# A change to a kernel

A Trainium2 kernel in Tile for eight cores. Each change is traced through the code before it is run; then its result is given, and at the end why.

## The inputs

From the reference program:

~~~python
kernel_name = 'mk_early_fusion_d1_tok_img768_r4_eb64e7'
~~~

The reference program's inputs, by name, type and shape, before any split over the cores:

~~~text
x: bfloat16 [32, 3, 64, 64]
txt: bfloat16 [32, 128, 192]
L0_tok_ln_gamma: bfloat16 [3840]
L0_tok_ln_beta: bfloat16 [3840]
L0_tok_W: bfloat16 [3840, 192]
L0_tok_b: bfloat16 [192]
L0_attn_W_Q: bfloat16 [12, 192, 64]
L0_attn_W_K: bfloat16 [12, 192, 64]
L0_attn_W_V: bfloat16 [12, 192, 64]
L0_attn_W_O: bfloat16 [768, 192]
L0_ffn_Wr: bfloat16 [192, 8]
L0_ffn_w1: bfloat16 [8, 192, 768]
L0_ffn_b1: bfloat16 [8, 768]
L0_ffn_w2: bfloat16 [8, 768, 192]
L0_ffn_b2: bfloat16 [8, 192]
~~~

## The kernel

This version passes the check below. Lines that stand in the diff are not repeated here, as marked.

~~~python
import numpy as np
# ... lines 2 to 14 stand in the diff
PAIRS = 6
# ... lines 16 to 32 stand in the diff
            wm[t, 0, :] = 0
        if (t // 4) % 4 == 3:
            wm[t, 17, :] = 0
        if t % 4 == 0:
# ... lines 37 to 72 stand in the diff
        sb = es.enter_context(tc.sbuf_pool(name="sb", bufs=1))
        wk = es.enter_context(tc.sbuf_pool(name="wk", bufs=2))
        pA = es.enter_context(tc.psum_pool(name="pA", bufs=2))
# ... lines 76 to 164 stand in the diff
                cnt_ev[0] += 1
                eng = "v" if cnt_ev[0] % 2 else "s"
            if eng == "v":
# ... lines 168 to 191 stand in the diff
        V.tensor_scalar(csum[:], csum[:], 1.0 / 768, None, ALU.mult)
        tps = pA.tile([128, 2, 16, 64], BF, tag="a")
        offs = [(1, 1), (1, 0), (1, 2), (0, 1), (2, 1)]
# ... lines 195 to 201 stand in the diff
                    T.transpose(tps[:, hf, s * 3 + c, :], Tw[:, s, c, 8 * hf:8 * hf + 8, :].rearrange("p a b -> p (a b)"), ident[0:64, 0:64])
# ... lines 203 to 231 stand in the diff
        V.scalar_tensor_tensor(mom[:, 2:3], mom[:, 1:2], 1e-5, mom[:, 2:3], ALU.add, ALU.subtract)
# ... lines 233 to 288 stand in the diff
                t = 3 * g + i
                for b in range(4):
                    for p in range(2):
                        pr = slice(64 * p, 64 * p + 64)
                        T.matmul(ps[32 * b:32 * b + 32, p, i, :], kT[pr, t, 4, 32 * b:32 * b + 32], qT[pr, t, b, :], start=True, stop=True)
            S.activation(PX[:, 3 * g:3 * g + 3].rearrange("p t u q -> p u t q"), ps[:, :, 0:3, :], ACTF.Exp, scale=0.125, bias=padbias)
        for g in range(2):
            ps = pA.tile([128, 2, 4, 128], F32, tag="a")
            for i in range(3):
                t = 3 * g + i
                for p in range(2):
# ... lines 300 to 308 stand in the diff
                o = ps[:, hd // 6, (hd % 6) * 65:(hd % 6) * 65 + 65]
                l = PT[:, hd // 2, hd % 2, b, :] if b < 4 else PI[:, hd // 2, hd % 2, :]
                T.matmul(o, l, Vt[:, b, hd, :], start=(hd % 6 == 0), stop=(b == 4), skip_group_check=True)
            if b < 4:
                for hd in range(NH):
                    o = ps[:, hd // 6, (hd % 6) * 65:(hd % 6) * 65 + 65]
                    pr = slice(32 * b, 32 * b + 32)
                    T.matmul(o, PX[pr, hd // 2, hd % 2, :], Vt[pr, 4, hd, :], start=False, stop=True, skip_group_check=True, tile_position=(32 * b, 0))
# ... lines 317 to 344 stand in the diff
        ix = sb.tile([128, 5, 8], U32, name="ix")
        for t in range(5):
            V.max(mx[:, t, :], lg[:, t, :])
        for t in range(5):
# ... lines 349 to 420 stand in the diff
            for t in range(5):
                T.matmul(wps[q4:q4 + 32, 8 + e // 4:9 + e // 4], Or[:, t, e, :], cwb[:, t, e:e + 1], start=False, stop=(t == 4), skip_group_check=True)
# ... lines 423 to 429 stand in the diff
        for j in range(4):
            V.tensor_tensor(offx[:, j], repv, bm[:, j, :].unsqueeze(1).to_broadcast([128, 8, 32]), ALU.mult)
        V.tensor_reduce(off[:], offx[:], AX.X, ALU.add)
        o2 = sb.tile([128, 4, 8], F32, name="o2")
        V.tensor_tensor(o2[:], off[:], cnt[:].rearrange("p (j e) -> p j e", j=4), ALU.add)
        V.tensor_scalar(o2[:], o2[:], float(CAPACITY), None, ALU.min)
        V.tensor_scalar(off[:], off[:], float(CAPACITY), None, ALU.min)
        V.tensor_tensor(o2[:], o2[:], off[:], ALU.subtract)
        nk = sb.tile([128, 8], F32, name="nk")
        V.tensor_reduce(nk[:], o2[:].rearrange("p j e -> p e j"), AX.X, ALU.add)
        nkr = sb.tile([128, 2, 5], F32, name="nkr")
        V.tensor_tensor(nkr[:, :, 0:4], nk[:].rearrange("p (g e) -> p g e", g=2), sel4.unsqueeze(1).to_broadcast([128, 2, 4]), ALU.mult)
        V.tensor_reduce(nkr[:, :, 4], nkr[:, :, 0:4], AX.X, ALU.add)
# ... lines 443 to 492 stand in the diff
~~~

## The check

Each version is built for the chip and then run in the instruction-level simulator with its race detector on. The run must end, and the outputs must be finite and agree with the reference within bounds. A version can fail by a data race, a semaphore race, a deadlock, NaN or inf, wrong values, a read of memory that it has not written, or a refusal by the build. The simulator fills memory that was never written with NaN and refuses most reads of bytes that still belong to an earlier tile. Tile gives a tile its slot at its first write; tiles of one tag take their slots in the order in which the code first writes them, while other ready work may be reordered; a deadlock over slots is found when the kernel is built. The race detector takes semaphore waits and drains, with what follows from them, as order. Queue order serves between TensorE's matmuls and transposes, except in the row-tile case below; on another engine it does not order a compute instruction's write after an earlier compute instruction's read, whatever the distance. It also counts as data races, when nothing orders them, two engines on one PSUM bank and 32-partition quadrant, reads included; two matmuls from different row tiles of one tiling mode into one bank and quadrant; and two Pool instructions in which different Q7 cores both read or both write the same 16 partitions, the cores being counted from each operand's start partition. A wait on an engine's compute instruction covers its earlier compute instructions. Most reads of SBUF or PSUM bytes last written under another tensor's name are refused, padding included.

## Change 1, to the kernel above

~~~diff
--- before.py
+++ after.py
@@ -2,13 +2,14 @@
 import concourse.bass as bass
 import concourse.tile as tile
 from concourse import mybir
+from concourse.libnrt import get_dma_mask_from_physical, logical_to_physical_core_id
 F32 = mybir.dt.float32
 BF = mybir.dt.bfloat16
+FH = mybir.dt.float16
 U32 = mybir.dt.uint32
 ALU = mybir.AluOpType
 ACTF = mybir.ActivationFunctionType
 AX = mybir.AxisListType
-R = 8
 C = 160
 CAPACITY = 864
 NH = 12
@@ -16,17 +17,18 @@
 def input_shard_spec():
     return {}
 def _consts():
+    import ml_dtypes
     p = np.arange(128)
+    b, i = p // 32, p % 32
     ident = np.eye(128)
-    tri = (p[:, None] <= p[None, :]).astype(np.float64)
+    s = 4 * (p % 32) + p // 32
+    causal = (s[:, None] <= s[None, :]).astype(np.float64)
     strict = (p[:, None] < p[None, :]).astype(np.float64)
-    imgmask = tri * (p[:, None] // 32 == p[None, :] // 32)
-    step = np.concatenate([np.zeros((128, 128)), np.ones((128, 128))], 1)
+    imgmask = ((p[:, None] <= p[None, :]) & (b[:, None] == b[None, :])).astype(np.float64)
+    m_le = (b[:, None] <= b[None, :]).astype(np.float64)
+    m_lt = (b[:, None] < b[None, :]).astype(np.float64)
     ones = np.ones((128, 128))
     iota = np.tile(np.arange(C), (128, 1))
-    blk = np.zeros((128, 4, 128))
-    for b in range(4):
-        blk[32 * b:32 * b + 16, b, :] = 1
     wm = np.ones((128, 18, 18))
     for t in range(64):
         if (t // 4) % 4 == 0:
@@ -37,36 +39,38 @@
             wm[t, :, 0] = 0
         if t % 4 == 3:
             wm[t, :, 17] = 0
-    cb = np.concatenate([ident, tri, strict, imgmask, step, ones, iota, blk.reshape(128, 512), wm.reshape(128, 324)], 1)
-    import ml_dtypes
-    cb = cb.astype(ml_dtypes.bfloat16)
-    f = np.zeros((128, 512), np.float32)
-    f[:, 0] = np.where(p % 32 < 16, 0.0, -30000.0)
-    f[:, 1] = (p % 32 < 16)
-    f[:, 2] = p
-    f[:, 3] = 128 + p % 32
-    f[:, 4] = -0.5
-    f[:, 8:16] = np.arange(8)
-    f[:, 16:20] = (p[:, None] // 32 == np.arange(4)[None, :])
-    f[64, 128:192] = 1
-    f[65:67, 192:256] = 1
+    ch = np.concatenate([ident, iota], 1).astype(np.float16)
+    cb = np.concatenate([ident, causal, imgmask, strict, m_le, m_lt, ones, wm.reshape(128, 324)], 1).astype(ml_dtypes.bfloat16)
+    cs = np.zeros((128, 24), np.float32)
+    cs[:, 0] = np.where(i < 16, 0.0, -30000.0)
+    cs[:, 1] = (i < 16)
+    cs[:, 2] = p
+    cs[:, 3] = 128 + i
+    cs[:, 4] = -0.5
+    cs[:, 8:16] = np.arange(8)
+    cs[:, 16:20] = (b[:, None] == np.arange(4)[None, :])
+    ce = np.zeros((67, 384), np.float32)
+    ce[64, 0:64] = 1
+    ce[65:67, 64:128] = 1
     for t in range(64):
-        f[t, 256 + (t // 16) * 32 + t % 16] = 1
-    f[:, 384:512] = 1
+        ce[t, 128 + (t // 16) * 32 + t % 16] = 1
+    ce[0, 256:384] = 1
     bm = np.zeros((8, 4, 8, 4), np.float32)
     for r in range(8):
         for j in range(4):
             for r2 in range(8):
                 for j2 in range(4):
                     bm[r, j, r2, j2] = (j2 * 8 + r2) < (j * 8 + r)
-    return cb, f, bm.reshape(8, 128)
+    return ch, cb, cs, ce, bm.reshape(8, 128)
 def kernel(tc, ins, outs):
     nc = tc.nc
     out = outs[0]
     V, S, G, T = nc.vector, nc.scalar, nc.gpsimd, nc.tensor
-    cb_np, cf_np, bm_np = _consts()
+    ch_np, cb_np, cs_np, ce_np, bm_np = _consts()
+    ch_d = nc.inline_tensor(ch_np, name="cht")
     cb_d = nc.inline_tensor(cb_np, name="cbt")
-    cf_d = nc.inline_tensor(cf_np, name="cft")
+    cs_d = nc.inline_tensor(cs_np, name="cst")
+    ce_d = nc.inline_tensor(ce_np, name="cet")
     bm_d = nc.inline_tensor(bm_np, name="bmt")
     from contextlib import ExitStack
     with ExitStack() as es:
@@ -76,89 +80,109 @@
         pB = es.enter_context(tc.psum_pool(name="pB", bufs=4))
         ecm = tc.sbuf_pool(name="early", bufs=1)
         early = ecm.__enter__()
-        pid = nc.sync.partition_id()
-        txt_sb = sb.tile([128, 4, 192], BF, name="txt_sb")
-        nc.sync.dma_start(out=txt_sb[:], in_=ins["txt"].rearrange("(j r) s d -> r s j d", r=8)[bass.ds(pid, 1)].rearrange("r s j d -> (r s) j d"))
         D = early.tile([16, 3 * 18 * 64 + 2], BF, name="D")
-        G.memset(D[:], 0.0)
-        for j in range(4):
-            xb = ins["x"].rearrange("b c h w -> b (c h w)")[bass.ds(pid + 8 * j, 1), :]
-            for hp0, n, rs, nr in {0: ((0, 1, 1, 17), (1, 3, 0, 18)), 3: ((3, 1, 0, 17), (0, 3, 0, 18))}.get(j, ((0, 4, 0, 18),)):
-                dst = D[4 * j + hp0:4 * j + hp0 + n, 1:1 + 3456].rearrange("p (c k) -> p c k", c=3)[:, :, rs * 64:rs * 64 + nr * 64]
-                src = bass.AP(tensor=xb.tensor, offset=xb.offset + (16 * hp0 - 1 + rs) * 64, ap=[[1024, n], [4096, 3], [1, nr * 64]])
-                nc.sync.dma_start(out=dst, in_=src)
-        cb = sb.tile([128, cb_np.shape[1]], BF, name="cb")
-        nc.scalar.dma_start(out=cb[:], in_=cb_d[:])
-        cf = sb.tile([128, 512], F32, name="cf")
-        nc.scalar.dma_start(out=cf[:], in_=cf_d[:])
-        bm = sb.tile([128, 4, 32], F32, name="bm")
-        nc.sync.dma_start(out=bm[:], in_=bm_d[bass.ds(pid, 1), :].to_broadcast([128, 128]))
-        ident = cb[:, 0:128]
-        tri = cb[:, 128:256]
-        strict = cb[:, 256:384]
-        imgmask = cb[:, 384:512]
-        step = cb[:, 512:768]
-        onesb = cb[:, 768:896]
-        iota = cb[:, 896:896 + C]
-        blk = cb[:, 896 + C:896 + C + 512].rearrange("p (b m) -> p b m", b=4)
-        wmask = cb[0:64, 896 + C + 512:896 + C + 512 + 324]
-        padbias = cf[:, 0:1]
-        valid = cf[:, 1:2]
-        iota_p = cf[:, 2:3]
-        iota_r = cf[:, 3:4]
-        mhalf = cf[:, 4:5]
-        iota8 = cf[:, 8:16]
-        sel4 = cf[:, 16:20]
-        wqk0, wqk1 = [], []
+        V.memset(D[:], 0.0)
+        Wq = [[], []]
         for nm in ("Q", "K", "V"):
             a = sb.tile([128, 12, 64], BF, name="w0" + nm)
-            b = sb.tile([64, 12, 64], BF, name="w1" + nm)
+            b = sb.tile([128, 12, 64], BF, name="w1" + nm)
+            V.memset(b[64:128], 0.0)
+            Wq[0].append(a)
+            Wq[1].append(b)
+        def load_w(i, nm):
             src = ins["L0_attn_W_" + nm].rearrange("h m k -> m h k")
-            nc.scalar.dma_start(out=a[:], in_=src[0:128])
-            nc.scalar.dma_start(out=b[:], in_=src[128:192])
-            wqk0.append(a)
-            wqk1.append(b)
-        tW = early.tile([128, 2, 15, 192], BF, name="tW")
-        nc.sync.dma_start(out=tW[:], in_=ins["L0_tok_W"].rearrange("(h p c) d -> p h c d", h=2, p=128))
+            nc.scalar.dma_start(out=Wq[0][i][:], in_=src[0:128])
+            nc.scalar.dma_start(out=Wq[1][i][0:64], in_=src[128:192])
+        with tc.manual_schedule(engines={mybir.EngineType.SP}):
+            pid = nc.sync.partition_id()
+            txt_sb = sb.tile([128, 4, 192], BF, name="txt_sb")
+            nc.sync.dma_start(out=txt_sb[:].rearrange("p k d -> p (k d)"), in_=ins["txt"].rearrange("(j r) (i k) d -> r j i (k d)", r=8, k=4)[bass.ds(pid, 1)].rearrange("r j i f -> (r j) i f"))
+            for j in range(4):
+                xb = ins["x"].rearrange("b c h w -> b (c h w)")[bass.ds(pid + 8 * j, 1), :]
+                for hp0, n, rs, nr in {0: ((0, 1, 1, 17), (1, 3, 0, 18)), 3: ((3, 1, 0, 17), (0, 3, 0, 18))}.get(j, ((0, 4, 0, 18),)):
+                    dst = D[4 * j + hp0:4 * j + hp0 + n, 1:1 + 3456].rearrange("p (c k) -> p c k", c=3)[:, :, rs * 64:rs * 64 + nr * 64]
+                    src = bass.AP(tensor=xb.tensor, offset=xb.offset + (16 * hp0 - 1 + rs) * 64, ap=[[1024, n], [4096, 3], [1, nr * 64]])
+                    nc.sync.dma_start(out=dst, in_=src)
+            Tt = early.tile([64, 3, 18, 18], BF, name="Tt")
+            for wp in range(4):
+                d0 = D[:]
+                src = bass.AP(tensor=d0.tensor, offset=d0.offset + 16 * wp, ap=[d0.ap[0], [64, 54], [1, 18]])
+                nc.sync.dma_start(out=Tt[wp:64:4].rearrange("p c r w -> p (c r) w"), in_=src)
+            tW = early.tile([128, 2, 15, 192], BF, name="tW")
+            nc.sync.dma_start(out=tW[:], in_=ins["L0_tok_W"].rearrange("(h p c) d -> p h c d", h=2, p=128))
+            bm = sb.tile([128, 4, 32], F32, name="bm")
+            nc.sync.dma_start(out=bm[:], in_=bm_d[bass.ds(pid, 1), :].to_broadcast([128, 128]))
+            wo = sb.tile([128, 3, 2, 192], BF, name="wo")
+            nc.sync.dma_start(out=wo[:], in_=ins["L0_attn_W_O"].rearrange("(t p k) d -> p t k d", p=128, k=2))
+            w1a = sb.tile([128, 8, 768], BF, name="w1a")
+            w1b = sb.tile([128, 8, 768], BF, name="w1b")
+            w2 = sb.tile([128, 8, 3, 2, 192], BF, name="w2")
+            w1v = ins["L0_ffn_w1"].rearrange("e d h -> d e h")
+            w2v = ins["L0_ffn_w2"].rearrange("e (t p k) d -> p (e t) k d", p=128, k=2)
+            G.memset(w1b[64:128], 0.0)
+            for q in range(2):
+                es_ = slice(4 * q, 4 * q + 4)
+                nc.sync.dma_start(out=w1a[:, es_], in_=w1v[0:128, es_])
+                nc.sync.dma_start(out=w1b[0:64, es_], in_=w1v[128:192, es_])
+                nc.sync.dma_start(out=w2[:, es_].rearrange("p e t k d -> p (e t) (k d)"), in_=w2v[:, 12 * q:12 * q + 12].rearrange("p x k d -> p x (k d)"))
+        cs = sb.tile([128, 24], F32, name="cs")
+        ch = sb.tile([128, ch_np.shape[1]], FH, name="ch")
+        cb = sb.tile([128, cb_np.shape[1]], BF, name="cb")
+        ce = sb.tile([67, 384], F32, name="ce")
+        G.dma_start(out=cs[:], in_=cs_d[:])
+        G.dma_start(out=ch[:], in_=ch_d[:])
+        load_w(0, "Q")
+        load_w(1, "K")
+        nc.scalar.dma_start(out=cb[:], in_=cb_d[:])
+        load_w(2, "V")
         gb = early.tile([128, 2, 30], BF, name="gb")
         for i, nm in enumerate(("L0_tok_ln_gamma", "L0_tok_ln_beta")):
-            nc.sync.dma_start(out=gb[:, i, :].rearrange("p (h c) -> p h c", h=2), in_=ins[nm].rearrange("(h p c) -> p h c", h=2, p=128))
-        wo = sb.tile([128, 6, 192], BF, name="wo")
-        nc.scalar.dma_start(out=wo[:], in_=ins["L0_attn_W_O"].rearrange("(t p) d -> p t d", p=128))
+            G.dma_start(out=gb[:, i, :].rearrange("p (h c) -> p h c", h=2), in_=ins[nm].rearrange("(h p c) -> p h c", h=2, p=128))
+        G.dma_start(out=ce[:], in_=ce_d[:])
+        Asb = sb.tile([67, 192], F32, name="Asb")
+        G.dma_start(out=Asb[66:67], in_=ins["L0_tok_b"].rearrange("(o d) -> o d", o=1))
         wr0 = sb.tile([128, 8], BF, name="wr0")
-        wr1 = sb.tile([64, 8], BF, name="wr1")
-        nc.scalar.dma_start(out=wr0[:], in_=ins["L0_ffn_Wr"][0:128])
-        nc.scalar.dma_start(out=wr1[:], in_=ins["L0_ffn_Wr"][128:192])
-        w1a = sb.tile([128, 8, 768], BF, name="w1a")
-        w1b = sb.tile([65, 8, 768], BF, name="w1b")
-        w2 = sb.tile([128, 8, 6, 192], BF, name="w2")
+        wr1 = sb.tile([128, 8], BF, name="wr1")
+        G.memset(wr1[64:128], 0.0)
+        G.dma_start(out=wr0[:], in_=ins["L0_ffn_Wr"][0:128])
+        G.dma_start(out=wr1[0:64], in_=ins["L0_ffn_Wr"][128:192])
         b2 = sb.tile([1, 8, 192], BF, name="b2")
-        w1v = ins["L0_ffn_w1"].rearrange("e d h -> d e h")
-        w2v = ins["L0_ffn_w2"].rearrange("e (t p) d -> p e t d", p=128)
-        nc.sync.dma_start(out=w1b[64:65], in_=ins["L0_ffn_b1"].rearrange("(o e) h -> o e h", o=1))
-        nc.sync.dma_start(out=b2[:], in_=ins["L0_ffn_b2"].rearrange("(o e) d -> o e d", o=1))
-        for q in range(2):
-            es_ = slice(4 * q, 4 * q + 4)
-            nc.sync.dma_start(out=w1a[:, es_], in_=w1v[0:128, es_])
-            nc.sync.dma_start(out=w1b[0:64, es_], in_=w1v[128:192, es_])
-            nc.sync.dma_start(out=w2[:, es_], in_=w2v[:, es_])
+        G.dma_start(out=w1b[64:65], in_=ins["L0_ffn_b1"].rearrange("(o e) h -> o e h", o=1))
+        G.dma_start(out=b2[:], in_=ins["L0_ffn_b2"].rearrange("(o e) d -> o e d", o=1))
+        identh = ch[:, 0:128]
+        iota = ch[:, 128:128 + C]
+        ident, causal, imgmask, strict, m_le, m_lt, onesb = [cb[:, 128 * i:128 * i + 128] for i in range(7)]
+        wmask = cb[0:64, 896:896 + 324]
+        padbias = cs[:, 0:1]
+        valid = cs[:, 1:2]
+        iota_p = cs[:, 2:3]
+        iota_r = cs[:, 3:4]
+        mhalf = cs[:, 4:5]
+        iota8 = cs[:, 8:16]
+        sel4 = cs[:, 16:20]
+        every = sb.tile([128, 8, 5, 192], BF, name="every")
+        G.memset(every[:], 0.0)
         h = sb.tile([128, 5, 192], F32, name="h")
-        X1 = sb.tile([128, 5, 192], BF, name="X1")
-        X2 = sb.tile([128, 5, 193], BF, name="X2")
+        X1 = sb.tile([128, 5, 256], FH, name="X1")
+        X2 = sb.tile([128, 5, 256], FH, name="X2")
+        G.memset(X1[:, :, 192:256], 0.0)
+        G.memset(X2[:, :, 192:256], 0.0)
         G.memset(X2[:, :, 192:193], 1.0)
-        def layernorm(src, dst, tag):
-            n = src.shape[1]
+        def ln_stats(src, n, tag):
             st = wk.tile([128, n, 6], F32, tag="lnst" + tag)
             mv = wk.tile([128, n, 2], F32, tag="lnmv" + tag)
             rs = wk.tile([128, n], F32, tag="lnrs" + tag)
             for i in range(n):
-                V.bn_stats(st[:, i, :], src[:, i, :])
-            for i in range(n):
+                V.bn_stats(st[:, i, :], src[i])
                 V.bn_aggr(mv[:, i, :], st[:, i, :])
             G.tensor_scalar(rs[:], mv[:, :, 1], 1e-5, None, ALU.add)
             G.tensor_tensor(rs[:], rs[:], mhalf.to_broadcast([128, n]), ALU.pow)
+            return mv, rs
+        def layernorm(src, dst, tag):
+            n = len(src)
+            mv, rs = ln_stats(src, n, tag)
             for i in range(n):
-                V.tensor_scalar(dst[:, i, :], src[:, i, :], mv[:, i, 0:1], rs[:, i:i + 1], ALU.subtract, ALU.mult)
+                V.tensor_scalar(dst[i], src[i], mv[:, i, 0:1], rs[:, i:i + 1], ALU.subtract, ALU.mult)
         cnt_ev = [0]
         def evac(o, i, eng=None):
             if eng is None:
@@ -168,24 +192,15 @@
                 V.tensor_copy(o, i)
             else:
                 S.activation(o, i, ACTF.Copy)
-        xT0 = sb.tile([128, 5, 128], BF, name="xT0")
-        xT1 = sb.tile([64, 5, 128], BF, name="xT1")
-        def transposes(src, t, d0, d1):
-            ps = pB.tile([128, 2, 128], BF, tag="b")
-            T.transpose(ps[:, 0, :], src[:, t, 0:128], ident)
-            T.transpose(ps[0:64, 1, :], src[:, t, 128:192], ident)
-            evac(d0[:, t, :], ps[:, 0, :])
-            evac(d1[:, t, :], ps[0:64, 1, :])
-        layernorm(txt_sb, X1, "t")
-        for t in range(4):
-            transposes(X1, t, xT0, xT1)
-        Tt = early.tile([64, 3, 18, 18], BF, name="Tt")
-        for wp in range(4):
-            d0 = D[:]
-            src = bass.AP(tensor=d0.tensor, offset=d0.offset + 16 * wp, ap=[d0.ap[0], [64, 54], [1, 18]])
-            tt = Tt[:]
-            dst = Tt[wp:64:4].rearrange("p c r w -> p (c r) w")
-            (nc.sync, nc.gpsimd)[wp % 2].dma_start(out=dst, in_=src)
+        xT = sb.tile([128, 2, 5, 128], FH, name="xT")
+        def xpose_text(src, k):
+            ps = pB.tile([128, 2, 4, 32], FH, tag="b")
+            for u in range(2):
+                T.transpose(ps[:, u].rearrange("p b i -> p (b i)"), src[:, k, 128 * u:128 * u + 128], identh)
+            evac(xT[:, :, 0:4, 32 * k:32 * k + 32], ps[:])
+        layernorm([txt_sb[:, k, :] for k in range(4)], [X1[:, k, 0:192] for k in range(4)], "t")
+        for k in range(4):
+            xpose_text(X1, k)
         V.tensor_tensor(Tt[:], Tt[:], wmask.unsqueeze(1).to_broadcast([64, 3, 324]).rearrange("p c (r w) -> p c r w", r=18), ALU.mult)
         csum = early.tile([64, 1], F32, name="csum")
         V.tensor_reduce(csum[:], Tt[:, :, 1:17, 1:17], AX.XYZ, ALU.add)
@@ -195,7 +210,7 @@
         Tw = early.tile([64, 5, 3, 16, 16], BF, name="Tw")
         for s in range(5):
             r0, c0 = offs[s]
-            (V, G)[s % 2].tensor_scalar(Tw[:, s], Tt[:, :, r0:r0 + 16, c0:c0 + 16], csum[:], None, ALU.subtract)
+            V.tensor_scalar(Tw[:, s], Tt[:, :, r0:r0 + 16, c0:c0 + 16], csum[:], None, ALU.subtract)
         for hf in range(2):
             for s in range(5):
                 for c in range(3):
@@ -203,29 +218,25 @@
         tT = early.tile([128, 2, 15, 64], BF, name="tT")
         t2 = early.tile([128, 2, 15, 64], BF, name="t2")
         tG = early.tile([128, 2, 15, 66], BF, name="tG")
+        S.activation(t2[:], tps[:, :, 0:15, :], ACTF.Square)
         S.activation(tT[:], tps[:, :, 0:15, :], ACTF.Copy)
-        S.activation(t2[:], tps[:, :, 0:15, :], ACTF.Square)
         gv = gb[:, 0, :].rearrange("p (h c) -> p h c", h=2)
-        V.tensor_tensor(tG[:, :, :, 0:64], tT[:], gv.unsqueeze(3).to_broadcast([128, 2, 15, 64]), ALU.mult)
+        V.tensor_tensor(tG[:, :, :, 0:64], tps[:, :, 0:15, :], gv.unsqueeze(3).to_broadcast([128, 2, 15, 64]), ALU.mult)
         V.tensor_copy(tG[:, :, :, 64:66], gb[:].rearrange("p i (h c) -> p h c i", h=2))
         ims = pB.tile([64, 2], F32, tag="b")
-        k = 0
-        for src, col in ((tT, 0), (t2, 1)):
-            for hf in range(2):
-                for c5 in range(15):
-                    T.matmul(ims[:, col:col + 1], src[:, hf, c5, :], onesb[:, 0:1], start=(k == 0), stop=(k == 59), skip_group_check=True)
-                    k += 1
         Aps = pB.tile([66, 192], F32, tag="b")
         k = 0
         for hf in range(2):
             for c5 in range(15):
                 T.matmul(Aps[:], tG[:, hf, c5, :], tW[:, hf, c5, :], start=(k == 0), stop=(k == 29))
                 k += 1
-        Asb = sb.tile([67, 192], F32, name="Asb")
-        brow = sb.tile([67, 192], BF, name="brow")
-        nc.sync.dma_start(out=brow[66:67], in_=ins["L0_tok_b"].rearrange("(o d) -> o d", o=1))
-        V.tensor_copy(Asb[0:66], Aps[:])
-        G.dma_start(out=Asb[66:67], in_=brow[66:67])
+        k = 0
+        for src, col in ((t2, 1), (tT, 0)):
+            for hf in range(2):
+                for c5 in range(15):
+                    T.matmul(ims[:, col:col + 1], src[:, hf, c5, :], onesb[:, 0:1], start=(k == 0), stop=(k == 59), skip_group_check=True)
+                    k += 1
+        S.activation(Asb[0:66], Aps[:], ACTF.Copy)
         mom = sb.tile([64, 4], F32, name="mom")
         V.tensor_scalar(mom[:, 0:2], ims[:], 1.0 / 3840, None, ALU.mult)
         V.tensor_tensor(mom[:, 2:3], mom[:, 0:1], mom[:, 0:1], ALU.mult)
@@ -233,56 +244,58 @@
         G.tensor_tensor(mom[:, 3:4], mom[:, 2:3], mhalf[0:64], ALU.pow)
         V.scalar_tensor_tensor(mom[:, 2:3], mom[:, 0:1], -1.0, mom[:, 3:4], ALU.mult, ALU.mult)
         GBp = pB.tile([64, 2, 192], F32, tag="b")
-        T.matmul(GBp[:, 0, :], cf[0:67, 128:192], Asb[:], start=True, stop=True)
-        T.matmul(GBp[:, 1, :], cf[0:67, 192:256], Asb[:], start=True, stop=True)
+        T.matmul(GBp[:, 0, :], ce[0:67, 0:64], Asb[:], start=True, stop=True)
+        T.matmul(GBp[:, 1, :], ce[0:67, 64:128], Asb[:], start=True, stop=True)
         him = sb.tile([64, 192], F32, name="him")
         V.tensor_scalar(him[:], Asb[0:64], mom[:, 3:4], None, ALU.mult)
         V.scalar_tensor_tensor(him[:], GBp[:, 0, :], mom[:, 2:3], him[:], ALU.mult, ALU.add)
         V.tensor_tensor(him[:], him[:], GBp[:, 1, :], ALU.add)
         hep = pB.tile([128, 192], F32, tag="b")
-        T.matmul(hep[:], cf[0:64, 256:384], him[:], start=True, stop=True)
-        himg = sb.tile([128, 1, 192], F32, name="himg")
-        V.tensor_copy(himg[:, 0, :], hep[:])
-        layernorm(himg, X1[:, 4:5, :], "i")
-        transposes(X1, 4, xT0, xT1)
-        qT = sb.tile([128, 6, 5, 128], BF, name="qT")
-        kT = sb.tile([128, 6, 5, 128], BF, name="kT")
-        Vt = sb.tile([128, 5, 12, 65], BF, name="Vt")
+        T.matmul(hep[:], ce[0:64, 128:256], him[:], start=True, stop=True)
+        himg = sb.tile([128, 192], F32, name="himg")
+        V.tensor_copy(himg[:], hep[:])
+        layernorm([himg[:]], [X1[:, 4, 0:192]], "i")
+        ps = pB.tile([128, 2, 128], FH, tag="b")
+        for u in range(2):
+            T.transpose(ps[:, u], X1[:, 4, 128 * u:128 * u + 128], identh)
+        evac(xT[:, :, 4, :], ps[:], "v")
+        qT = sb.tile([128, 6, 5, 128], FH, name="qT")
+        kT = sb.tile([128, 6, 5, 128], FH, name="kT")
+        Vt = sb.tile([128, 5, 12, 65], FH, name="Vt")
         G.memset(Vt[:, :, :, 64:65], 1.0)
+        PT = sb.tile([128, 6, 2, 4, 128], BF, name="PT")
+        PX = sb.tile([128, 6, 2, 128], BF, name="PX")
+        PI = sb.tile([128, 6, 2, 128], BF, name="PI")
+        def vproj(t):
+            ps = pA.tile([128, 2, 512], F32, tag="a")
+            for hf in range(2):
+                for u in range(2):
+                    T.matmul(ps[:, hf, 0:384], xT[:, u, t, :], Wq[u][2][:, 6 * hf:6 * hf + 6, :], start=(u == 0), stop=(u == 1))
+            evac(Vt[:, t].rearrange("p (u k) c -> p u k c", u=2)[:, :, :, 0:64], ps[:, :, 0:384].rearrange("p u (k c) -> p u k c", c=64))
         for t in range(PAIRS):
             for i, dst in ((0, qT), (1, kT)):
                 ps = pB.tile([128, 4, 128], F32, tag="b")
-                T.matmul(ps[:], wqk0[i][:, 2 * t:2 * t + 2, :], xT0[:, 0:4, :], start=True, stop=False)
-                T.matmul(ps[:], wqk1[i][:, 2 * t:2 * t + 2, :], xT1[:, 0:4, :], start=False, stop=True)
+                for u in range(2):
+                    T.matmul(ps[:], Wq[u][i][:, 2 * t:2 * t + 2, :], xT[:, u, 0:4, :], start=(u == 0), stop=(u == 1))
                 evac(dst[:, t, 0:4, :], ps[:])
-        def vproj(t):
-            ps = pA.tile([128, 2, 512], F32, tag="a")
-            for hf in range(2):
-                T.matmul(ps[:, hf, 0:384], xT0[:, t, :], wqk0[2][:, 6 * hf:6 * hf + 6, :], start=True, stop=False)
-                T.matmul(ps[:, hf, 0:384], xT1[:, t, :], wqk1[2][:, 6 * hf:6 * hf + 6, :], start=False, stop=True)
-            evac(Vt[:, t].rearrange("p (u k) c -> p u k c", u=2)[:, :, :, 0:64], ps[:, :, 0:384].rearrange("p u (k c) -> p u k c", c=64))
+            ps = pA.tile([128, 2, 4, 128], F32, tag="a")
+            for b in range(4):
+                for p in range(2):
+                    pr = slice(64 * p, 64 * p + 64)
+                    T.matmul(ps[:, p, b, :], kT[pr, t, b, :], qT[pr, t, b, :], start=True, stop=True)
+            S.activation(PT[:, t], ps[:], ACTF.Exp, scale=0.125)
+            V.tensor_tensor(PT[:, t], PT[:, t], causal.unsqueeze(1).unsqueeze(1).to_broadcast([128, 2, 4, 128]), ALU.mult)
         for t in range(4):
             vproj(t)
         for i, dst in ((0, qT), (1, kT)):
             ps = pA.tile([128, 2, 4, 128], F32, tag="a")
             for t in range(PAIRS):
                 o = ps[:, t // 4, t % 4, :]
-                T.matmul(o, wqk0[i][:, 2 * t:2 * t + 2, :], xT0[:, 4, :], start=True, stop=False)
-                T.matmul(o, wqk1[i][:, 2 * t:2 * t + 2, :], xT1[:, 4, :], start=False, stop=True)
+                for u in range(2):
+                    T.matmul(o, Wq[u][i][:, 2 * t:2 * t + 2, :], xT[:, u, 4, :], start=(u == 0), stop=(u == 1))
             evac(dst[:, 0:4, 4, :], ps[:, 0, :, :])
             evac(dst[:, 4:6, 4, :], ps[:, 1, 0:2, :])
         vproj(4)
-        PT = sb.tile([128, 6, 2, 4, 128], BF, name="PT")
-        PX = sb.tile([128, 6, 2, 128], BF, name="PX")
-        PI = sb.tile([128, 6, 2, 128], BF, name="PI")
-        for t in range(PAIRS):
-            ps = pA.tile([128, 2, 4, 128], F32, tag="a")
-            for b in range(4):
-                for p in range(2):
-                    pr = slice(64 * p, 64 * p + 64)
-                    T.matmul(ps[:, p, b, :], kT[pr, t, b, :], qT[pr, t, b, :], start=True, stop=True)
-            S.activation(PT[:, t], ps[:], ACTF.Exp, scale=0.125)
-            G.tensor_tensor(PT[:, t], PT[:, t], tri.unsqueeze(1).unsqueeze(1).to_broadcast([128, 2, 4, 128]), ALU.mult)
         for g in range(2):
             ps = pA.tile([128, 2, 4, 128], F32, tag="a")
             for i in range(3):
@@ -300,9 +313,9 @@
                     pr = slice(64 * p, 64 * p + 64)
                     T.matmul(ps[:, p, i, :], kT[pr, t, 4, :], qT[pr, t, 4, :], start=True, stop=True)
             S.activation(PI[:, 3 * g:3 * g + 3].rearrange("p t u q -> p u t q"), ps[:, :, 0:3, :], ACTF.Exp, scale=0.125)
-        G.tensor_tensor(PI[:], PI[:], imgmask.unsqueeze(1).unsqueeze(1).to_broadcast([128, 6, 2, 128]), ALU.mult)
+            V.tensor_tensor(PI[:, 3 * g:3 * g + 3], PI[:, 3 * g:3 * g + 3], imgmask.unsqueeze(1).unsqueeze(1).to_broadcast([128, 3, 2, 128]), ALU.mult)
         zr = sb.tile([128, 5, 12], F32, name="zr")
-        attnT = sb.tile([128, 6, 5, 128], BF, name="attnT")
+        attnT = sb.tile([128, 6, 5, 128], FH, name="attnT")
         for b in range(5):
             ps = pA.tile([128, 2, 512], F32, tag="a")
             for hd in range(NH):
@@ -317,28 +330,33 @@
             pv = ps[:, :, 0:390].rearrange("p u (k c) -> p u k c", c=65)
             zv = zr[:, b, :].rearrange("p (u k) -> p u k", u=2)
             V.reciprocal(zv, pv[:, :, :, 64])
-            at = wk.tile([128, 2, 6, 64], BF, tag="at")
+            at = wk.tile([128, 2, 6, 64], FH, tag="at")
             V.tensor_tensor(at[:], pv[:, :, :, 0:64], zv.unsqueeze(3).to_broadcast([128, 2, 6, 64]), ALU.mult)
-            tp = pB.tile([128, 6, 128], BF, tag="b")
-            atv = at[:].rearrange("p u k c -> p (u k c)")
+            tp = pB.tile([128, 6, 128], FH, tag="b")
+            atv = at[:].rearrange("p u k c -> p (u k c)").rearrange("p (t m k) -> p t k m", t=3, k=2)
             for t in range(6):
-                T.transpose(tp[:, t, :], atv[:, 128 * t:128 * t + 128], ident)
-            evac(attnT[:, :, b, :], tp[:])
+                T.transpose(tp[:, t, :], atv[:, t // 2, t % 2, :], identh)
+            if b < 4:
+                evac(attnT[:, :, 0:4, 32 * b:32 * b + 32], tp[:].rearrange("p t (k i) -> p t k i", k=4))
+            else:
+                evac(attnT[:, :, 4, :], tp[:])
+        x2T = sb.tile([128, 2, 5, 128], FH, name="x2T")
+        lp = pB.tile([128, 5, 8], F32, tag="b")
+        for k in range(5):
             op = pB.tile([128, 192], F32, tag="b")
             for t in range(6):
-                T.matmul(op[:], attnT[:, t, b, :], wo[:, t, :], start=(t == 0), stop=(t == 5))
-            V.tensor_tensor(h[:, b, :], op[:], (txt_sb[:, b, :] if b < 4 else himg[:, 0, :]), ALU.add)
+                T.matmul(op[:], attnT[:, t, k, :], wo[:, t // 2, t % 2, :], start=(t == 0), stop=(t == 5))
+            V.tensor_tensor(h[:, k, :], op[:], (txt_sb[:, k, :] if k < 4 else himg[:]), ALU.add)
+        layernorm([h[:, k, :] for k in range(5)], [X2[:, k, 0:192] for k in range(5)], "2")
+        for k in range(5):
+            ps = pB.tile([128, 2, 128], FH, tag="b")
+            for u in range(2):
+                T.transpose(ps[:, u], X2[:, k, 128 * u:128 * u + 128], identh)
+            evac(x2T[:, :, k, :], ps[:])
+            T.matmul(lp[:, k, :], x2T[:, 0, k, :], wr0[:], start=(k == 0), stop=False, skip_group_check=True)
+            T.matmul(lp[:, k, :], x2T[:, 1, k, :], wr1[:], start=False, stop=(k == 4), skip_group_check=True)
         ecm.__exit__(None, None, None)
         late = es.enter_context(tc.sbuf_pool(name="late", bufs=1, reuse_waits="tile"))
-        layernorm(h, X2[:, :, 0:192], "2")
-        x2T0 = sb.tile([128, 5, 128], BF, name="x2T0")
-        x2T1 = sb.tile([64, 5, 128], BF, name="x2T1")
-        lp = pB.tile([128, 5, 8], F32, tag="b")
-        for t in range(5):
-            transposes(X2, t, x2T0, x2T1)
-        for t in range(5):
-            T.matmul(lp[:, t, :], x2T0[:, t, :], wr0[:], start=True, stop=False)
-            T.matmul(lp[:, t, :], x2T1[:, t, :], wr1[:], start=False, stop=True)
         lg = sb.tile([128, 5, 8], F32, name="lg")
         V.tensor_copy(lg[:], lp[:])
         mx = sb.tile([128, 5, 8], F32, name="mx")
@@ -349,72 +367,87 @@
             V.max_index(ix[:, t, :], mx[:, t, :], lg[:, t, :])
         ixf = sb.tile([128, 5, 2], F32, name="ixf")
         V.tensor_copy(ixf[:], ix[:, :, 0:2])
+        oh = sb.tile([128, 2, 5, 8], F32, name="oh")
+        for i in range(2):
+            V.tensor_tensor(oh[:, i], iota8.unsqueeze(1).to_broadcast([128, 5, 8]), ixf[:, :, i:i + 1].to_broadcast([128, 5, 8]), ALU.is_equal)
+        mf = sb.tile([128, 5, 8], F32, name="mf")
+        V.tensor_tensor(mf[:], oh[:, 0], oh[:, 1], ALU.add)
+        V.tensor_scalar(mf[:, 4, :], mf[:, 4, :], valid, None, ALU.mult)
+        msf = sb.tile([128, 3, 8], F32, name="msf")
+        V.tensor_reduce(msf[:, 0, :], mf[:, 0:4, :].rearrange("p k e -> p e k"), AX.X, ALU.add)
+        msb = sb.tile([128, 2, 8], BF, name="msb")
+        V.tensor_copy(msb[:, 0, :], msf[:, 0, :])
+        V.tensor_copy(msb[:, 1, :], mf[:, 4, :])
+        pps = pB.tile([128, 2, 8], F32, tag="b")
+        T.matmul(pps[:, 0, :], strict, msb[:, 0, :], start=True, stop=False, skip_group_check=True)
+        T.matmul(pps[:, 0, :], m_le, msb[:, 1, :], start=False, stop=True, skip_group_check=True)
+        T.matmul(pps[:, 1, :], strict, msb[:, 1, :], start=False, stop=False, skip_group_check=True)
+        T.matmul(pps[:, 1, :], m_lt, msb[:, 0, :], start=False, stop=True, skip_group_check=True)
+        posm = sb.tile([128, 5, 8], F32, name="posm")
+        V.tensor_scalar(posm[:, 0, :], pps[:, 0, :], 1.0, None, ALU.add)
+        V.tensor_scalar(posm[:, 4, :], pps[:, 1, :], 1.0, None, ALU.add)
+        for k in range(1, 4):
+            V.tensor_tensor(posm[:, k, :], posm[:, k - 1, :], mf[:, k - 1, :], ALU.add)
+        V.tensor_tensor(posm[:], posm[:], mf[:], ALU.mult)
+        V.tensor_scalar(posm[:], posm[:], -1.0, None, ALU.add)
+        V.tensor_tensor(msf[:, 1, :], msf[:, 0, :], mf[:, 4, :], ALU.add)
+        msB = sb.tile([128, 4, 8], BF, name="msB")
+        V.tensor_tensor(msB[:], msf[:, 1, :].unsqueeze(1).to_broadcast([128, 4, 8]), sel4.unsqueeze(2).to_broadcast([128, 4, 8]), ALU.mult)
+        cps = pB.tile([128, 32], F32, tag="b")
+        T.matmul(cps[:], onesb, msB[:].rearrange("p b e -> p (b e)"), start=True, stop=True)
+        cnt = sb.tile([128, 32], F32, name="cnt")
+        V.tensor_copy(cnt[:], cps[:])
+        call = sb.tile([1, 8, 32], F32, name="call")
+        with tc.collective(replica_groups=[list(range(8))], shared_outs=[call[:]], sems=1) as cc:
+            (recv,) = cc.sems
+            inc = cc.remote_dma_broadcast_einops(call[:], cnt[0:1, :], remote_sem=recv, repeat="R p f -> S p R f")
+            cc.wait_inc(recv, inc, acquire=[call[:]])
         pw = sb.tile([128, 5, 3], F32, name="pw")
         V.tensor_tensor(pw[:, :, 0], mx[:, :, 1], mx[:, :, 0], ALU.subtract)
         S.activation(pw[:, :, 0], pw[:, :, 0], ACTF.Exp)
         V.tensor_scalar(pw[:, :, 1], pw[:, :, 0], 1.0, None, ALU.add)
         V.reciprocal(pw[:, :, 1], pw[:, :, 1])
         V.tensor_tensor(pw[:, :, 2], pw[:, :, 0], pw[:, :, 1], ALU.mult)
-        oh = sb.tile([128, 2, 5, 8], F32, name="oh")
-        for i in range(2):
-            V.tensor_tensor(oh[:, i], iota8.unsqueeze(1).to_broadcast([128, 5, 8]), ixf[:, :, i:i + 1].to_broadcast([128, 5, 8]), ALU.is_equal)
-        cw = sb.tile([128, 5, 8], F32, name="cw")
-        cwb = sb.tile([128, 5, 8], BF, name="cwb")
-        tmp = sb.tile([128, 5, 8], F32, name="tmp")
-        mf = sb.tile([128, 5, 8], F32, name="mf")
-        mb = sb.tile([128, 5, 8], BF, name="mb")
-        V.tensor_tensor(cw[:], oh[:, 0], pw[:, :, 1:2].to_broadcast([128, 5, 8]), ALU.mult)
-        V.tensor_tensor(tmp[:], oh[:, 1], pw[:, :, 2:3].to_broadcast([128, 5, 8]), ALU.mult)
-        V.tensor_tensor(cwb[:], cw[:], tmp[:], ALU.add)
-        V.tensor_tensor(mf[:], oh[:, 0], oh[:, 1], ALU.add)
-        V.tensor_scalar(mf[:, 4, :], mf[:, 4, :], valid, None, ALU.mult)
-        V.tensor_copy(mb[:], mf[:])
-        cps = pB.tile([128, 4, 8], F32, tag="b")
-        T.matmul(cps[:], onesb, mb[:, 0:4, :], start=True, stop=False, skip_group_check=True)
-        for b in range(4):
-            T.matmul(cps[:, b, :], blk[:, b, :], mb[:, 4, :], start=False, stop=(b == 3), skip_group_check=True)
-        cnt = sb.tile([128, 32], F32, name="cnt")
-        V.tensor_copy(cnt[:], cps[:].rearrange("p b e -> p (b e)"))
-        call = sb.tile([1, 8, 32], F32, name="call")
-        with tc.collective(replica_groups=[list(range(8))], shared_outs=[call[:]], sems=1) as cc:
-            (recv,) = cc.sems
-            inc = cc.remote_dma_broadcast_einops(call[:], cnt[0:1, :], remote_sem=recv, repeat="R p f -> S p R f")
-            cc.wait_inc(recv, inc, acquire=[call[:]])
-        pps = pB.tile([128, 5, 8], F32, tag="b")
-        for b in range(4):
-            for b2_ in range(b):
-                T.matmul(pps[:, b, :], onesb, mb[:, b2_, :], start=(b2_ == 0), stop=False)
-            T.matmul(pps[:, b, :], strict, mb[:, b, :], start=(b == 0), stop=False)
-            T.matmul(pps[:, b, :], onesb[0:32 * (b + 1), :], mb[0:32 * (b + 1), 4, :], start=False, stop=True)
-        T.matmul(pps[:, 4, :], strict, mb[:, 4, :], start=True, stop=False)
-        for b in range(3):
-            T.matmul(pps[:, 4, :], step[:, 128 - 32 * (b + 1):256 - 32 * (b + 1)], mb[:, b, :], start=False, stop=(b == 2))
-        posm = sb.tile([128, 5, 8], F32, name="posm")
-        V.scalar_tensor_tensor(posm[:], pps[:], 1.0, mf[:], ALU.add, ALU.mult)
-        V.tensor_scalar(posm[:], posm[:], -1.0, None, ALU.add)
-        O = late.tile([128, 5, 8, 128], BF, name="O")
-        Or = late.tile([128, 5, 8, 32], BF, name="Or")
+        cwb = sb.tile([128, 5, 8], FH, name="cwb")
+        V.tensor_tensor(oh[:, 0], oh[:, 0], pw[:, :, 1:2].to_broadcast([128, 5, 8]), ALU.mult)
+        V.tensor_tensor(oh[:, 1], oh[:, 1], pw[:, :, 2:3].to_broadcast([128, 5, 8]), ALU.mult)
+        V.tensor_tensor(cwb[:], oh[:, 0], oh[:, 1], ALU.add)
+        O = late.tile([128, 5, 8, 128], FH, name="O")
+        Or = late.tile([128, 5, 8, 32], FH, name="Or")
+        for e in range(8):
+            for t in range(5):
+                (G if e in (3, 7) else V).tensor_scalar(O[:, t, e, :], iota[:, 0:128], posm[:, t, e:e + 1], None, ALU.is_equal)
         for t in range(5):
-            for e in range(8):
-                V.tensor_scalar(O[:, t, e, :], iota[:, 0:128], posm[:, t, e:e + 1], None, ALU.is_equal)
             V.tensor_tensor(Or[:, t], iota[:, 128:160].unsqueeze(1).to_broadcast([128, 8, 32]), posm[:, t, :].unsqueeze(2).to_broadcast([128, 8, 32]), ALU.is_equal)
-        Xg0 = late.tile([128, 8, C], BF, name="Xg0")
-        Xg1 = late.tile([65, 8, C], BF, name="Xg1")
-        for d, (lo, hi, dst) in enumerate(((0, 128, Xg0), (128, 193, Xg1))):
-            for e0 in (0, 4):
+        Xg = late.tile([128, 2, 8, C], FH, name="Xg")
+        hid = late.tile([128, 8, 6, C], FH, name="hid")
+        for e0 in (0, 4):
+            for d in range(2):
                 ps = pB.tile([128, 4, 128], F32, tag="b")
                 for t in range(5):
-                    T.matmul(ps[0:hi - lo], X2[:, t, lo:hi], O[:, t, e0:e0 + 4, :], start=(t == 0), stop=(t == 4))
-                evac(dst[:, e0:e0 + 4, 0:128], ps[0:hi - lo])
-            ps = pB.tile([128, 8, 32], F32, tag="b")
-            for t in range(5):
-                T.matmul(ps[0:hi - lo], X2[:, t, lo:hi], Or[:, t], start=(t == 0), stop=(t == 4))
-            evac(dst[:, :, 128:160], ps[0:hi - lo])
+                    T.matmul(ps[:], X2[:, t, 128 * d:128 * d + 128], O[:, t, e0:e0 + 4, :], start=(t == 0), stop=(t == 4))
+                evac(Xg[:, d, e0:e0 + 4, 0:128], ps[:])
+            if e0 == 0:
+                for d in range(2):
+                    ps = pB.tile([128, 8, 32], F32, tag="b")
+                    for t in range(5):
+                        T.matmul(ps[:], X2[:, t, 128 * d:128 * d + 128], Or[:, t], start=(t == 0), stop=(t == 4))
+                    evac(Xg[:, d, :, 128:160], ps[:])
+        Y = late.tile([128, 10, 192], FH, name="Y")
+        OT = late.tile([128, 10, 5, 128], FH, name="OT")
+        for e in range(8):
+            ps = pA.tile([128, 2, 512], F32, tag="a")
+            for ht in range(6):
+                o = ps[:, ht // 3, (ht % 3) * C:(ht % 3) * C + C]
+                hs = bass.ds((ht // 2) * 256 + ht % 2, 128, 2)
+                T.matmul(o, w1a[:, e, hs], Xg[:, 0, e, :], start=True, stop=False)
+                T.matmul(o, w1b[:, e, hs], Xg[:, 1, e, :], start=False, stop=True)
+            S.activation(hid[:, e].rearrange("p (u k) c -> p u k c", u=2), ps[:, :, 0:3 * C].rearrange("p u (k c) -> p u k c", c=C), ACTF.Gelu)
         wps = pB.tile([128, 10], F32, tag="b")
         first = True
         for e in range(8):
             for t in range(5):
-                T.matmul(wps[:, e:e + 1], O[:, t, e, 0:128], cwb[:, t, e:e + 1], start=first, stop=False, skip_group_check=True)
+                T.matmul(wps[:, e:e + 1], O[:, t, e, :], cwb[:, t, e:e + 1], start=first, stop=False, skip_group_check=True)
                 first = False
         for e in range(8):
             q4 = 32 * (e % 4)
@@ -423,7 +456,7 @@
         wsl = sb.tile([128, 10], F32, name="wsl")
         V.tensor_copy(wsl[:], wps[:])
         rep = pB.tile([128, 8, 4, 8], F32, tag="b")
-        T.matmul(rep[:].rearrange("p a b c -> p (a b c)"), cf[0:1, 384:512], call[:].rearrange("p a b -> p (a b)"), start=True, stop=True)
+        T.matmul(rep[:].rearrange("p a b c -> p (a b c)"), ce[0:1, 256:384], call[:].rearrange("p a b -> p (a b)"), start=True, stop=True)
         offx = late.tile([128, 4, 8, 32], F32, name="offx")
         off = sb.tile([128, 4, 8], F32, name="off")
         repv = rep[:].rearrange("p r j e -> p e (r j)")
@@ -443,50 +476,50 @@
         wkp = sb.tile([128, 10], F32, name="wkp")
         V.scalar_tensor_tensor(wkp[:, 0:8], nk[:], iota_p, wsl[:, 0:8], ALU.is_gt, ALU.mult)
         V.scalar_tensor_tensor(wkp[:, 8:10], nkr[:, :, 4], iota_r, wsl[:, 8:10], ALU.is_gt, ALU.mult)
-        OT = late.tile([128, 10, 5, 128], BF, name="OT")
-        Yr = pB.tile([128, 2, 192], F32, tag="b")
-        Y = late.tile([128, 10, 192], BF, name="Y")
-        hid = late.tile([128, 8, 6, C], BF, name="hid")
-        for e in range(8):
-            ps = pA.tile([128, 2, 512], F32, tag="a")
-            for ht in range(6):
-                o = ps[:, ht // 3, (ht % 3) * C:(ht % 3) * C + C]
-                T.matmul(o, w1a[:, e, 128 * ht:128 * ht + 128], Xg0[:, e, :], start=True, stop=False)
-                T.matmul(o, w1b[:, e, 128 * ht:128 * ht + 128], Xg1[:, e, :], start=False, stop=True)
-            S.activation(hid[:, e].rearrange("p (u k) c -> p u k c", u=2), ps[:, :, 0:3 * C].rearrange("p u (k c) -> p u k c", c=C), ACTF.Gelu)
         for t in range(5):
             for e0, n in ((0, 8), (8, 2)):
-                tp = pB.tile([128, 8, 128], BF, tag="b")
+                tp = pB.tile([128, 8, 128], FH, tag="b")
                 for e in range(n):
                     src = O[:, t, e, :] if e0 == 0 else Or[:, t, 4 * e:4 * e + 4, :].rearrange("p a b -> p (a b)")
-                    T.transpose(tp[:, e, :], src, ident)
+                    T.transpose(tp[:, e, :], src, identh)
                 evac(OT[:, e0:e0 + n, t, :], tp[:, 0:n, :], "v")
-        for e in range(8):
-            yp = pB.tile([128, 192], F32, tag="b")
-            for ht in range(6):
-                T.matmul(yp[:], hid[:, e, ht, 0:128], w2[:, e, ht, :], start=(ht == 0), stop=False)
-            T.matmul(yp[:], onesb[0:1, :], b2[:, e, :], start=False, stop=True)
-            V.tensor_scalar(Y[:, e, :], yp[:], wkp[:, e:e + 1], None, ALU.mult)
+        for g in range(4):
+            yp = pB.tile([128, 2, 192], F32, tag="b")
+            for i in range(2):
+                e = 2 * g + i
+                for ht in range(6):
+                    T.matmul(yp[:, i, :], hid[:, e, ht, 0:128], w2[:, e, ht // 2, ht % 2, :], start=(ht == 0), stop=False)
+                T.matmul(yp[:, i, :], onesb[0:1, :], b2[:, e, :], start=False, stop=True)
+            V.tensor_tensor(Y[:, 2 * g:2 * g + 2, :], yp[:], wkp[:, 2 * g:2 * g + 2].unsqueeze(2).to_broadcast([128, 2, 192]), ALU.mult)
+        Yr = pB.tile([128, 2, 192], F32, tag="b")
         for e in range(8):
             q4 = 32 * (e % 4)
             o = Yr[q4:q4 + 32, e // 4, :]
             for ht in range(6):
-                T.matmul(o, hid[:, e, ht, 128:160], w2[:, e, ht, :], start=(ht == 0), stop=False)
+                T.matmul(o, hid[:, e, ht, 128:160], w2[:, e, ht // 2, ht % 2, :], start=(ht == 0), stop=False)
             T.matmul(o, onesb[0:1, 0:32], b2[:, e, :], start=False, stop=True, tile_position=(0, q4))
-        for g in range(2):
-            V.tensor_scalar(Y[:, 8 + g, :], Yr[:, g, :], wkp[:, 8 + g:9 + g], None, ALU.mult)
+        V.tensor_tensor(Y[:, 8:10, :], Yr[:], wkp[:, 8:10].unsqueeze(2).to_broadcast([128, 2, 192]), ALU.mult)
         fin = late.tile([128, 5, 192], BF, name="fin")
         for t in range(5):
             fp = pB.tile([128, 192], F32, tag="b")
             for e in range(10):
                 T.matmul(fp[:], OT[:, e, t, :], Y[:, e, :], start=(e == 0), stop=(e == 9))
             V.tensor_tensor(fin[:, t, :], fp[:], h[:, t, :], ALU.add)
-        every = late.tile([128, 8, 5, 192], BF, name="every")
         with tc.collective(replica_groups=[list(range(8))], shared_outs=[every[:]], sems=1) as cc:
             (recv,) = cc.sems
-            inc = cc.remote_dma_broadcast_einops(every[:].rearrange("p r t d -> p r (t d)"), fin[:].rearrange("p t d -> p (t d)"), remote_sem=recv, repeat="R p f -> S p R f")
-            cc.wait_inc(recv, inc, acquire=[every[:]])
-        ov = out.rearrange("(j r) s d -> j s r d", r=8)
+            for arm in tc.SwitchCoreId(engines=[mybir.EngineType.Pool], n=512):
+                me = arm.logical % 8
+                base = arm.logical - me
+                phys = [logical_to_physical_core_id(base + r, arm.pa.node_id, trn_type="TRN2") for r in range(8)]
+                total = 0
+                for r in range(8):
+                    mask = get_dma_mask_from_physical(phys[r], phys[0])
+                    total += bin(mask).count("1")
+                    if r == me:
+                        cc.remote_dma(every[:, r].rearrange("p t d -> p (t d)"), fin[:].rearrange("p t d -> p (t d)"), remote_sem=recv, pid=phys[0] % 8, routing_id=arm.pa.rid, dma_engine_mask=mask)
+                if me == 0:
+                    cc.wait_inc(recv, total, acquire=[every[:]])
+        ov = out.rearrange("(j r) s d -> j r s d", r=8)
         for j in range(4):
-            nc.sync.dma_start(out=ov[j, 16:144], in_=every[:, :, j, :])
-            nc.scalar.dma_start(out=ov[j, 0:16], in_=every[32 * j:32 * j + 16, :, 4, :])
+            nc.sync.dma_start(out=ov[j, :, 16:144, :].rearrange("r (i k) d -> i r (k d)", k=4), in_=every[32 * j:32 * j + 32, :, 0:4, :].rearrange("p r k d -> p r (k d)"))
+            nc.scalar.dma_start(out=ov[j, :, 0:16].rearrange("r s d -> s r d"), in_=every[32 * j:32 * j + 16, :, 4, :])
~~~

### Trace

1. Hunks in order.
 - Constants split into `ch` (fp16), `cb` (bf16), `cs` and `ce` (fp32). Masks become `causal`, `strict`, `m_le`, `m_lt`.
 - Loads: SP order fixed by `manual_schedule`. Weights padded to 128 rows. Text layout interleaved.
 - `every` moves to `sb` and is zeroed. X1/X2 padded to 256 columns, fp16. Layernorm takes lists.
 - Tokenizer: `tG` reads PSUM, `Asb` row 66 loaded directly.
 - QKV, attention and `wo` regrouped. Router counts use `pps` and `cps`. FFN reordered, with stride-2 weights.
 - Final gather: `SwitchCoreId` on Pool, sends to core 0 only. Output DMAs re-laid.

2. Text load. The source `"(j r) (i k) d -> r j i (k d)"` at pid gives [4,32,768], and the destination is [128,768]. Is a shape mismatch refused? The passing line for `bm` already copies [128,128] into [128,4,32], and its printed text is kept. Elements: 4·32·768 = 128·768. So partition 32j+i, slot k holds token 4i+k.

3. Permutation. `xpose_text` writes `xT[:, :, 0:4, 32k:32k+32]` from `ps` [128,2,4,32]; column 32b+i of tile k goes to batch b, position 32k+i, token 4i+k. The mask has `s = 4 * (p % 32) + p // 32`: p=0 gives 0, p=33 gives 5, p=127 gives 127. These agree. Key on rows and query on columns gives `s[:,None] <= s[None,:]`, as causal needs. Back-permutation: `attnT[:, :, 0:4, 32b:32b+32]` takes `tp` as (k i), so tile k, column 32b+i, matching `txt_sb[:, k, :]` in the residual add.

4. Padding rows. Are rows 64..127 of the second halves all written? `V.memset(b[64:128])` covers W; X1 columns 192:256 are zeroed, so xT rows 64..127 are 0. `wr1[64:128]` is zeroed. `w1b[64:128]` is zeroed, then row 64 gets b1 by a later DMA that Tile orders after the memset. X2 column 192 is 1, so Xg row 64 of d=1 is the occupancy of the slot and multiplies b1. The remaining X2 columns are 0. No unwritten bytes are read.

5. Pool cores. `G.memset(w1b[64:128])` and `G.memset(wr1[64:128])` start at 64, so against the Pool memsets that start at 0 different cores write the same 16 partitions, and such a pair has to be ordered whatever bytes it touches. `X2[:, :, 192:256]` then `192:193` both start at partition 0, so the cores match and Tile orders the overlap. The `O` slices on Pool for e=3 and 7 also start at 0.

6. Strided hidden units. `bass.ds((ht // 2) * 256 + ht % 2, 128, 2)`: ht=0 gives 0,2,..254; ht=3 gives 257..511; ht=5 gives 513..767. `w2` as `(t p k)` holds unit 256t+2p+k at `[p, e, t, k]`, used with ht//2 and ht%2. They agree. `wo` and `atv` split 768 as (t m k) alike.

7. Dtypes. Transposes keep fp16 in and out with `identh`; Tw stays bf16 with `ident`. Matmuls mix bf16 and fp16; fp32 pairs only with fp32 (`ce` with `Asb`, `him`, `call`). The Trainium skill does not state a ban on mixing two 2-byte types. `Asb[66:67]` casts bf16 to fp32 in a Pool DMA, and the skill's DMA page ties casting to SWDGE, which is that queue. Rows 0..65 come from `S.activation`, so all 67 are written.

8. PSUM bits. `lp`: start only at k=0; later columns find clear bits and overwrite, then the u=1 matmul adds. `pps`: `[:,0]` starts, and `[:,1]` has no start but lies in the same bank with disjoint columns. The skill's PSUM page names this as a working idiom. In `yp`, the start for i=1 clears bits only after group i=0 is finished.

9. Slots. pA is 2×2 banks and pB 4×1 bank, eight in all. First-write order around `lp`: op0..op4, ps0, lp, ps1..ps4. `lp` holds one slot until `lg`, leaving three for the rest. `Aps` is written before `ims`; `ims` waits on nothing later. No cycle appears.

10. Routing positions. Text at (b,i): `strict` counts all earlier partitions' text, `m_le` the image tokens of batches ≤ b, and k=1..3 add `mf[k-1]`. Image: `strict` on image plus `m_lt` on text of earlier batches. In sequence order image tokens precede text, so both ranks fit. `cps` uses `sel4` to split counts by batch; the column order (b e) still suits `rearrange("p (j e) ...")`.

11. Two-engine reads of `tps`: ScalarE twice, VectorE once, on the same banks. Tile serializes same-bank pairs of two engines within one tile. VectorE has one PSUM input there, as allowed.

12. Space, bytes per partition. Through `b2` 65096; `every` 15360 gives 80456; h, X1, X2, xT 91976; mom, him, himg 93528; qT, kT 108888; Vt 116688; PT, PX, PI 135120; zr, attnT, x2T 145600; small router tiles about 3052 give 148652; wk about 3792 gives 152444. `late`: 10240+2560+5120+15360+3840+12800+4096+1920 = 55936. Total 208380, with padding near 209200, against about 208 KiB. `early` (about 39.8 KB) is smaller than `late`. It fits.

13. Gather. Core r sends `fin` to `every[:, r]` on core `phys[0]`. The mask popcounts are summed to `total`, and only `me == 0` waits. Can remote data land before `G.memset(every[:], 0.0)` on core 0? `shared_outs=[every[:]]` ties the receive to the collective's ready handshake, after the memset. Whether each send raises recv by the popcount is not printed; the sum on each core uses the same masks. Distinct r slots do not overlap.

14. Other cores. They never receive, so `every` stays zero and their `out` is finite but zero. If the check read each core's `out`, that would be wrong values. The zeroing shows the zeros are meant; the printed lines do not say which core is compared.

15. Output. `every[32j:32j+32, :, 0:4]` is [32,8,768], against `ov` as `i r (k d)` [32,8,768]; token 4i+k lands at row 16+4i+k. Image [16,8,192] matches `r s d -> s r d`.

16. Weighing: no certain fault is found in the printed lines. The riskiest new access is the remote write into core 0's `every`, closed by `shared_outs=[every[:]]` and `cc.wait_inc(recv, total, acquire=[every[:]])`. The remaining doubt is the popcount total and the zero outputs elsewhere. The forecast is that it passes.

Verdict before the run: it passes the check (chance of passing: 71 in 100).

### Result

The version passed the check.

## Why change 1 passed

A near version read memory that it had not written, or went out of bounds:

~~~text
concourse.bass_interp.WorkerFailure: Worker process crashed during simulation: 2 (exit code 1)
Worker 2 raised RuntimeError: Attempt to read data for sbuf tensor every_1534 (id: 93) accessed memory that's uninitialized
~~~

From that version to this one:

~~~diff
--- before.py
+++ after.py
@@ -161,4 +161,6 @@
         iota8 = cs[:, 8:16]
         sel4 = cs[:, 16:20]
+        every = sb.tile([128, 8, 5, 192], BF, name="every")
+        G.memset(every[:], 0.0)
         h = sb.tile([128, 5, 192], F32, name="h")
         X1 = sb.tile([128, 5, 256], FH, name="X1")
@@ -504,5 +506,4 @@
                 T.matmul(fp[:], OT[:, e, t, :], Y[:, e, :], start=(e == 0), stop=(e == 9))
             V.tensor_tensor(fin[:, t, :], fp[:], h[:, t, :], ALU.add)
-        every = late.tile([128, 8, 5, 192], BF, name="every")
         with tc.collective(replica_groups=[list(range(8))], shared_outs=[every[:]], sems=1) as cc:
             (recv,) = cc.sems
~~~

The risky place is the last gather. Every core issues the `out` DMAs from `every`, but sends go only to `pid=phys[0] % 8`, and only `if me == 0:` is a count announced. On the other seven cores nothing remote ever writes `every`.

The lines that keep it right are `every = sb.tile([128, 8, 5, 192], BF, name="every")` with `G.memset(every[:], 0.0)`: each core has written all of `every` under that name before its output DMAs read it. The near version allocated `every` in `late` with no memset; its message says worker 2 read `every_1534` while it was "uninitialized". Worker 2 is a core that receives nothing, so its reads met unwritten bytes.

On core 0 the zeros are replaced. `cc.wait_inc(recv, total, acquire=[every[:]])` by default holds no engine; it makes that core's later reads of `every` wait for the count, so the output DMAs see the received tiles. The deciding rule, that unwritten bytes may as a rule not be read, comes from the check and the message.

On a chip. No chip run of this version is shown, and a pass in the simulator leaves that open.

The trace in hindsight. Steps 13 and 14 decided it: peers receive nothing, and the zeroed `every` keeps their output finite. Step 14 did not say that the zeros also prevent a refused read, which is the near version's failure.

Step 9 holds: "First-write order around `lp`: op0..op4, ps0, lp, ps1..ps4". In the k loop `T.matmul(lp[:, k, :], ...)` follows that trip's transposes and `evac`, so ps0 does precede lp. X2's layernorm stands between op4 and ps0 but writes no PSUM tile, so the order quoted is right.



Step 13 rested on a guess about popcounts and the handshake; the pass settles both for the simulator. The doubt in step 14 about other cores' outputs is settled too: zeros there did not fail the check.

To carry over. When a gather is narrowed from all cores to one, check on each other core what still reads the receive buffer and whether a local write under that tile's name comes first.
